# A change to a kernel

A Trainium2 kernel in raw Bass. Each change is traced through the code before it is run; then its result is given, and at the end why.

## The inputs

From the reference program:

~~~python
kernel_name = 'mk_gps_d1_gnn_r8_85a073'
~~~

The reference program's inputs, by name, type and shape:

~~~text
x: float32 [1250, 1024]
src: int32 [41250]
dst: int32 [41250]
L0_gnn_W: float32 [1024, 1024]
L0_gnn_b: float32 [1024]
L0_mix_Wq: float32 [1024, 1024]
L0_mix_bq: float32 [1024]
L0_mix_Wk: float32 [1024, 1024]
L0_mix_bk: float32 [1024]
L0_mix_Wv: float32 [1024, 1024]
L0_mix_bv: float32 [1024]
L0_mix_Wo: float32 [1024, 1024]
L0_mix_bo: float32 [1024]
L0_ffn_w1_w: float32 [512, 1024]
L0_ffn_w1_s: float32 [512]
L0_ffn_w2_w: float32 [512, 1024]
L0_ffn_w2_s: float32 [512]
L0_ffn_h1_w: float32 [512, 512]
L0_ffn_h1_s: float32 [512]
L0_ffn_h2_w: float32 [512, 512]
L0_ffn_h2_s: float32 [512]
L0_ffn_w3_w: float32 [1024, 512]
L0_ffn_w3_s: float32 [1024]
~~~

## The kernel

This version passes the check below. Parts that the changes do not touch are left out, as marked.

~~~python
from contextlib import ExitStack
import concourse.bass as bass
from concourse import mybir
F32 = mybir.dt.float32
F32R = mybir.dt.float32r
BF16 = mybir.dt.bfloat16
F16 = mybir.dt.float16
I32 = mybir.dt.int32
U16 = mybir.dt.uint16
I16 = mybir.dt.int16
ALU = mybir.AluOpType
ACT = mybir.ActivationFunctionType
AX = mybir.AxisListType
RMAX = bass.bass_isa.ReduceOp.max
P = 128
N = 1250
D = 1024
HID = 512
E = 41250
NT = -(-N // P)
KD = D // P
KH = HID // P
HALF = 512
NCH = -(-E // P)
ROWL = 328
STATIC_CHUNKS = 3
CAPACITY = STATIC_CHUNKS * P
LAST_FIRST = P * ROWL - CAPACITY
EXTRA_CHUNKS = 2
EX_COL = 64
OH_BUFS = 4
KEY_BUFS = 4
LOADED = 7
WIN = 10
WCOLS = WIN * NT
WPT = -(-P // WIN)
NWIN = (NT - 1) * WPT - (-(N - (NT - 1) * P) // WIN)
KEY_SLOTS = STATIC_CHUNKS * WPT + 1
ROW_COLS = ROWL + 2
# ... lines 40 to 47 stand in the diff
LO_POOL = 10
LO_DVE = 40
SECOND = 64
BY_HAND = (*range(66, 72), *range(74, 80))
LO_FIRST = (3, 5, 7)
WO_BUFS = 4
PH_BUFS = 3
XR_BUFS = 3
EXACT_COUNT = 4096
LN_EPS = 1e-5
DEN_EPS = 1e-6
NEVER = 2000
KV0, Q0, G0, M0, A0, B0, C0, D0, E0 = 0, 32, 48, 64, 72, 80, 88, 92, 96
NSLICE = 104
MIX_ORDER = [4, 5, 6, 7, 8, 9, 3, 2, 1, 0]
EARLY = [(f, o, 369) for o in (512, 881) for f in range(KD)]
LATE = [(f, o, 256) for o in (256, 0) for f in range(KD)]
PIECES = EARLY + LATE
LATE_BUFS = 4
def pieces_of(t):
    return range(2 * t, 2 * t + 2) if t < len(EARLY) // 2 else range(0)
def pieces_before(t):
    return len(EARLY) + (0 if t >= 4 else KD if t >= 2 else 2 * KD)
def tile_of(i):
    return i if i < NT else MIX_ORDER[i - NT]
GATED = [(f, c) for c in (2, 1, 0) for f in range(2)] + [(2 + f, c) for c in range(3) for f in range(2)]
def rows(t):
    return min(P, N - t * P)
def q_chunk(i):
    s, r = divmod(i, 12)
    return 4 * s + r % 4, r // 4
def units():
    u = [("kv", s, t) for s in range(4) for t in range(NT)]
    u += [("q", 0, 0), ("z", 0)]
    u += [("q", *q_chunk(i)) for i in range(1, 24)]
    u += [("h", 0, t) for t in range(NT)]
    u += [("h", 1, t) for t in range(NT)]
    u += [("m", 0, p) for p in range(KD)]
    u += [("agg", half, t) for t in range(NT) for half in range(2)]
    for g in range(2):
        u += [("mix", 0, MIX_ORDER[g])] + [("m", 1, 4 * g + p) for p in range(4)]
    u += [("mix", 0, MIX_ORDER[2])] + [("mix", 1, t) for t in MIX_ORDER[:3]]
    u += [("mix", half, t) for t in MIX_ORDER[3:] for half in range(2)]
    for f, c in GATED:
        u += [("a", f, c), ("b", f, c)]
    u += [("g1", f, c) for c in range(3) for f in range(KH)]
    u += [("g2", f, c) for c in range(3) for f in range(KH)]
# ... lines 95 to 118 left out
def build(nc, x, src_rows, dst_rows, wslices, wo, bkv, bq, gb, bo, scales, w3s, out):
    with ExitStack() as ctx:
        def sb(name, shape, dt, where=ctx):
            return where.enter_context(nc.sbuf_tensor(name, shape, dt))
        def sem(name):
            return ctx.enter_context(nc.semaphore(name))
        PS = ctx.enter_context(nc.psum_tensor("PS", [P, 8, 512], F32))
        act_t = sb("act_t", [P, 2, KD, N], F32R)
        ring = sb("ring", [P, RING, 2, 512], F32R)
        stage = sb("stage", [P, STAGE_B, 512], F32)
        ident = sb("ident", [P, P], F32)
        ones = sb("ones", [P, P], F32)
        st_blk = sb("st_blk", [P, KD, P], F32)
        dinv = sb("dinv", [P, NT], F32)
        deg = sb("deg", [P, 4, NT], F32)
        bq_sb = sb("bq_sb", [P, KD], F32)
        scl = sb("scl", [P, 4, KH], F32)
        cmx = sb("cmx", [P, 16], F32)
        stats = sb("stats", [P, 2, 12], F32)
        eps_sb = cmx[:, 15:16]
        mv = sb("mv", [P, 2, 2], F32)
        ln = sb("ln", [P, 2, 6], F32)
        big_i = sb("big_i", [P, 1], I32)
        more_i = sb("more_i", [P, 1], I32)
        bounds = sb("bounds", [P, NWIN], I32)
        with ExitStack() as r1:
            stage_x = sb("stage_x", [P, STAGE_A - STAGE_B, 512], F32, r1)
        wo_sb = sb("wo_sb", [P, WO_BUFS, 512], F32)
        ph_in = sb("ph_in", [P, PH_BUFS, 418], F32)
        with ExitStack() as r2:
            oh_src = sb("oh_src", [P, OH_BUFS, STATIC_CHUNKS, P, 2], BF16, r2)
            oh_dst = sb("oh_dst", [P, OH_BUFS, STATIC_CHUNKS, WCOLS, 2], BF16, r2)
            iota_2 = sb("iota_2", [P, P, 2], I16, r2)
            kraw = sb("kraw", [P, KEY_BUFS, WPT, STATIC_CHUNKS, 2], F32, r2)
            key_off = sb("key_off", [P, NWIN, 2], I16, r2)
            ex_src = sb("ex_src", [P, EXTRA_CHUNKS, P], BF16, r2)
            ex_dst = sb("ex_dst", [P, EXTRA_CHUNKS, WCOLS], BF16, r2)
            ctile = sb("ctile", [P, 2, NT, P], U16, r2)
            keys = sb("keys", [P, ROWL + EXTRA_CHUNKS, 2], F32, r2)
            kcur = sb("kcur", [P, 2, 2, KEY_SLOTS], I16, r2)
            cadd = sb("cadd", [P, 8, P], U16, r2)
            kb = sb("kb", [P, 2, 256], F32, r2)
            vt = sb("vt", [P, 2, 256], F32, r2)
            kmin = sb("kmin", [P, 2, 256], F32, r2)
            kexp = sb("kexp", [P, 2, 256], F32, r2)
            phik = sb("phik", [P, 2, 256], F32, r2)
            ksum = sb("ksum", [P, D], F32, r2)
            iota_c = sb("iota_c", [P, P], F16, r2)
# ... lines 167 to 174 stand in the diff
            m1 = sb("m1", [P, 2, KD, 512], F32R, r2)
            bo_sb = sb("bo_sb", [P, D], F32, r2)
        hid_t = sb("hid_t", [P, 2, KH, N], F32R)
        sb("pad2", [P, 2 * NT * 512 - 2 * KH * N], F32)
        with ExitStack() as r3:
            xrow = sb("xrow", [P, 2, D], F32, r3)
            xn = sb("xn", [P, 2, D], F32, r3)
            e_src = sb("e_src", [P, ROWL], I32, r3)
            e_dst = sb("e_dst", [P, ROWL + 1], I32, r3)
            e_hi = sb("e_hi", [P, ROWL], I32, r3)
            d_row = sb("d_row", [P, ROW_COLS], F32, r3)
            below = sb("below", [P, ROWL], F32, r3)
            row_of = sb("row_of", [P, NWIN + 1], F32, r3)
            thr = sb("thr", [P, NT * WPT], F32, r3)
            thr_g = sb("thr_g", [P, 1], F32, r3)
            first_d = sb("first_d", [P, 1], F32, r3)
            unsorted = sb("unsorted", [P, 1], F32, r3)
            start_g = sb("start_g", [P, 1], F32, r3)
            starts = sb("starts", [P, NWIN + 1], F32, r3)
            sizes = sb("sizes", [P, NWIN + 2], F32, r3)
            iota_i = sb("iota_i", [P, P], I32, r3)
            kvb = sb("kvb", [P, 2, 512], F32, r3)
        with ExitStack() as r3:
            z_hl = sb("z_hl", [P, 2, 2, 32], F32R, r3)
# ... lines 199 to 205 stand in the diff
            cf = sb("cf", [P, 2, NT, P], F32R, r3)
            clo = sb("clo", [P, NT, P], F32R, r3)
            xh = sb("xh", [P, 2, 512], F32, r3)
            gt = sb("gt", [P, 512], F32, r3)
            gb_sb = sb("gb_sb", [P, 2, 512], F32, r3)
        xr = sb("xr", [P, XR_BUFS, D], F32)
        xn2 = sb("xn2", [P, 2, D], F32)
        sil = sb("sil", [P, 2, 418], F32)
        hb = sb("hb", [P, 2, 418], F32)
        w3s_sb = sb("w3s_sb", [P, D], F32)
        rec_d = nc.dram_tensor("rec_d", [6, 4, 2, 418], F32, kind="Internal").ap()
        phin_d = nc.dram_tensor("phin_d", [KD, P, N], F32, kind="Internal").ap()
        keys_d = nc.dram_tensor("keys_d", [P * ROWL, 2], F32, kind="Internal").ap()
        ct_d = nc.dram_tensor("ct_d", [NT, P, NT * P], U16, kind="Internal").ap()
        x1_d = nc.dram_tensor("x1_d", [N, D], F32, kind="Internal").ap()
        x2_d = nc.dram_tensor("x2_d", [N, D], F32, kind="Internal").ap()
        acc_full = sem("acc_full")
        acc_free = [sem(f"acc_free{b}") for b in range(NBANK)]
        stage_in = [sem(f"stage_in{i}") for i in range(STAGE_A)]
        w_hi = sem("w_hi")
        w_ready = sem("w_ready")
        w_used = sem("w_used")
        consts = sem("consts")
        edges_in = sem("edges_in")
        small_in = sem("small_in")
        x_in = [sem(f"x_in{i}") for i in range(2)]
        kvb_in = [sem(f"kvb_in{i}") for i in range(2)]
        var_ready = sem("var_ready")
        std_ready = sem("std_ready")
        xn_first = sem("xn_first")
        rstd_ready = sem("rstd_ready")
        xn_ready = sem("xn_ready")
        tr_done = sem("tr_done")
        tr_hi = sem("tr_hi")
        tr_lo = sem("tr_lo")
        rows_known = sem("rows_known")
        rows_got = sem("rows_got")
        starts_known = sem("starts_known")
        starts_got = sem("starts_got")
        keys_stored = sem("keys_stored")
        ex_cleared = sem("ex_cleared")
        bounds_ready = sem("bounds_ready")
        keys_ready = sem("keys_ready")
        keys_got = [sem(f"keys_got{i}") for i in range(NT)]
        kcur_ready = sem("kcur_ready")
        kmin_ready = sem("kmin_ready")
# ... lines 252 to 274 left out
        rec_stored = sem("rec_stored")
# ... lines 276 to 278 left out
        phin_ready = sem("phin_ready")
        phin_stored = [sem(f"phin_stored{i}") for i in range(PHI_BUFS)]
# ... lines 281 to 299 left out
        ph_late = [sem(f"ph_late{i}") for i in range(LATE_BUFS)]
        ph_hi = sem("ph_hi")
        ph_lo = sem("ph_lo")
        xr_in = [sem(f"xr_in{i}") for i in range(XR_BUFS)]
        x2_stored = [sem(f"x2_stored{i}") for i in range(XR_BUFS)]
        w3s_in = sem("w3s_in")
        hid_hi = sem("hid_hi")
        hid_lo = sem("hid_lo")
        g_hi = sem("g_hi")
        g_lo = sem("g_lo")
        y_in = [sem(f"y_in{i}") for i in range(XR_BUFS)]
        y_ready = sem("y_ready")
        y_stored = [sem(f"y_stored{i}") for i in range(XR_BUFS)]
        dve_chain = sem("dve_chain")
        pool_chain = sem("pool_chain")
        def tr_bank(i):
            return 3 if i >= NT and i % 2 else 5
        def bank(i):
            return i % NBANK
        def wait_read(eng, i):
            eng.wait_ge(acc_free[bank(i)], i // NBANK + 1)
        def wait_full(eng, i):
            eng.wait_ge(acc_full, i + 1)
        def slice_ready(k):
            return k + 1 if k < M0 else k + 1 - KD
        def wait_released(eng, k):
            if k in (A0 - RING, A0 - RING + 1):
                wait_full(eng, UNIT["agg", 1, NT - 1])
            elif k in SLAB_END:
                wait_full(eng, SLAB_END[k])
            else:
                eng.wait_ge(w_used, k + 1 - sum(e < k for e in SLAB_END))
        def slot(k):
            return k % RING if k < M0 else (k - KD) % RING
        def hs1(hl, t):
            if t < NT - 2:
                k, o = 4 * (t % 2), t // 2 * P
                return act_t[0:rows(t), hl, k:k + 4, o:o + P]
            return ring[0:rows(t), 4 + t - (NT - 2), hl, :].rearrange("p (a b) -> p a b", a=4)
        def piece_in(i):
            n = PIECES[i][2]
            if i < len(EARLY):
                return ph_in[:, i % PH_BUFS, 0:n]
            j = (i - len(EARLY)) % LATE_BUFS
            return ph_in[:].rearrange("p a b -> p (a b)")[:, n * j:n * j + n]
        def as_rows(ap, half):
            return ap.rearrange("p (a b) -> p a b", a=4) if half else ap
        def h_rows(half, hl, t):
            return hs1(hl, t) if half else hs[0:rows(t), hl, t, :]
        slices = list(range(M0)) + list(range(A0, NSLICE))
        def stage_slot(n):
            return n % STAGE_A if n < SECOND else (n - SECOND) % STAGE_A
        stage_uses = [[n for n in range(len(slices)) if stage_slot(n) == i] for i in range(STAGE_A)]
        def stage_buf(n):
            i = stage_slot(n)
            return stage[:, i, :] if i < STAGE_B else stage_x[:, i - STAGE_B, :]
        def loads_freed_by(n):
            uses = stage_uses[stage_slot(n)]
            i = uses.index(n) + 1
            return [m for m in uses[i:i + 1] if not n < SECOND <= m or stage_slot(m) < STAGE_B]
        def weight_hi(eng, copy, n):
            k = slices[n]
            i = stage_slot(n)
            eng.wait_ge(stage_in[i], 16 * (stage_uses[i].index(n) + 1))
            if k >= RING:
                wait_released(eng, k - RING)
            copy(ring[:, slot(k), 0, :], stage_buf(n)).then_inc(w_hi, 1)
        def weight_lo(eng, n):
            k = slices[n]
            eng.wait_ge(w_hi, n + 1)
            if n:
                eng.wait_ge(w_ready, n)
            eng.tensor_tensor(ring[:, slot(k), 1, :], stage_buf(n),
                              ring[:, slot(k), 0, :].bitcast(F32), ALU.subtract).then_inc(w_ready, 1)
        def xrows(d, t):
            return d[t * P:t * P + rows(t), :]
        block = ctx.enter_context(nc.Block())
        @block.sync
        def _(sp):
            sp.dma_start(xrow[:, 0, :], xrows(x, 0)).then_inc(x_in[0], 16)
            sp.dma_start(xrow[:, 1, :], xrows(x, 1)).then_inc(x_in[1], 16)
            sp.dma_start(e_src[:], src_rows).then_inc(edges_in, 16)
            sp.dma_start(e_dst[:], dst_rows).then_inc(edges_in, 16)
            for s in range(2):
                sp.dma_start(kvb[:, s, :], bkv[s:s + 1, :].to_broadcast([P, 512])).then_inc(kvb_in[s], 16)
            sp.dma_start(bq_sb[:], bq).then_inc(small_in, 16)
            sp.dma_start(scl[:], scales).then_inc(small_in, 16)
            for t in range(2, NT):
                sp.wait_ge(xn_ready, t - 1)
                sp.dma_start(xrow[0:rows(t), t % 2, :], xrows(x, t)).then_inc(x_in[t % 2], 16)
            def kvb_load(s):
                sp.wait_ge(s_done, (NT + 1) * (s - 1))
                sp.dma_start(kvb[:, s % 2, :], bkv[s:s + 1, :].to_broadcast([P, 512])).then_inc(kvb_in[s % 2], 16)
            def phin_store(i):
                f, c = q_chunk(i)
                o, n = CHUNKS[c]
                sp.wait_ge(phin_ready, i + 1)
                sp.dma_start(phin_d[f, :, o:o + n], phiq[:, i % PHI_BUFS, 0:n]).then_inc(phin_stored[i % PHI_BUFS], 16)
            def rec_store(g):
                n = CHUNKS[g % 3][1]
                sp.wait_ge(rec_ready, g + 1)
                sp.dma_start(rec_d[g].rearrange("a b n -> (a b) n")[:, 0:n], rec[0:8, 0:n]).then_inc(rec_stored, 16)
            def rec_spread(g, j):
                n = CHUNKS[g % 3][1]
                sp.wait_ge(rec_stored, 16 * (g + 1))
                if g >= 1:
                    sp.wait_ge(phin_ready, 4 * (g - 1) + j + 1)
                for h in range(2):
                    sp.dma_start(rec_all[64 * h:64 * h + 64, j, 0:n],
                                 rec_d[g, j, h:h + 1, 0:n].to_broadcast([64, n])).then_inc(rec_in[j], 16)
            def keys_load(dt):
                if dt == 0:
                    sp.wait_ge(bounds_ready, 1)
                    sp.wait_ge(keys_stored, 16)
                if dt >= KEY_BUFS:
                    sp.wait_ge(kcur_ready, dt - KEY_BUFS + 1)
                for j in range(0, groups_of(dt), LOADED):
                    w = WPT * dt + j
                    m = min(LOADED, groups_of(dt) - j)
                    _, firsts = nc.values_load_multi_w_load_instructions(bounds[0:1, w:w + m], engines=[mybir.EngineType.SP],
                                                                         min_val=0, max_val=LAST_FIRST)
                    for i, first in enumerate(firsts):
                        sp.dma_start(kraw[:, dt % KEY_BUFS, j + i],
                                     keys_d[bass.ds(first, CAPACITY), :].rearrange("(p c) k -> p c k", p=P)).then_inc(keys_got[dt], 16)
            sp.wait_ge(keys_ready, 1)
            sp.dma_start(keys_d.rearrange("(p c) k -> p (c k)", p=P),
                         keys[:, 0:ROWL].rearrange("p c k -> p (c k)")).then_inc(keys_stored, 16)
            for dt in range(KEY_BUFS):
                keys_load(dt)
            for step in range(64):
                if step in (NT + 1, 2 * NT + 1):
                    kvb_load(step // NT + 1)
                for dt in (tile_ended(step - 1) if step >= 1 else []):
                    sp.wait_ge(ct_ready, dt + 1)
# ... lines 434 to 450 stand in the diff
                sp.wait_ge(ct_stored[b], 16 * NT // 2)
            def xh_load(i):
                t, half = divmod(i, 2)
                if i >= 2:
                    sp.wait_ge(x1_stored[half], 16 * t)
                sp.dma_start(xh[0:rows(t), half, :],
                             x[t * P:t * P + rows(t), half * 512:half * 512 + 512]).then_inc(xh_in[half], 16)
            def wo_load(i):
                half, p = divmod(i, KD)
                if i >= WO_BUFS:
                    wait_full(sp, UNIT["m", (i - WO_BUFS) // KD, (i - WO_BUFS) % KD])
                sp.dma_start(wo_sb[:, i % WO_BUFS, :], wo[p, :, half * 512:half * 512 + 512]).then_inc(wo_in[i % WO_BUFS], 16)
            def ph_load(i):
                f, o, n = PIECES[i]
                j = i - len(EARLY)
                if j >= LATE_BUFS:
                    sp.wait_ge(ph_lo, i - LATE_BUFS + 1)
                elif j >= 0:
                    sp.wait_ge(ph_lo, len(EARLY))
                elif i >= PH_BUFS:
                    sp.wait_ge(ph_lo, i - PH_BUFS + 1)
                sp.dma_start(piece_in(i), phin_d[f, :, o:o + n]).then_inc(
                    ph_late[j % LATE_BUFS] if j >= 0 else ph_loaded[i % PH_BUFS], 16)
            def xr_load(j):
                t, b = MIX_ORDER[j], j % XR_BUFS
                if j >= XR_BUFS:
                    sp.wait_ge(x2_stored[b], 16 * (j // XR_BUFS))
                    sp.wait_ge(xn_ready, NT + j - XR_BUFS + 1)
                sp.dma_start(xr[0:rows(t), b, :], xrows(x1_d, t)).then_inc(xr_in[b], 16)
            sp.dma_start(gb_sb[:].rearrange("p a b -> p (a b)"), gb.to_broadcast([P, D])).then_inc(gb_in, 16)
            xh_load(0)
            xh_load(1)
            sp.wait_ge(w_ready, HI_ACT)
            for p in range(WO_BUFS):
                wo_load(p)
            for j in range(PH_BUFS):
                ph_load(j)
            for p in range(WO_BUFS, KD):
                wo_load(p)
            for i in range(2 * NT):
                t, half = divmod(i, 2)
                if half == 0:
                    for j in pieces_of(t):
                        if j + PH_BUFS < len(EARLY):
                            ph_load(j + PH_BUFS)
                    if t == NT - 2:
# ... lines 497 to 501 left out
                if i == 2 * NT - 1:
                    wait_full(sp, UNIT["agg", 1, NT - 1])
                    sp.wait_ge(clo_ready, NT)
                    for b in range(2):
                        sp.wait_ge(x1_stored[b], 16 * (MIX_ORDER[XR_BUFS - 1] + 1))
                    xr_load(0)
                    sp.dma_start(bo_sb[:], bo.to_broadcast([P, D])).then_inc(bo_in, 16)
                    for j in range(1, XR_BUFS):
# ... lines 510 to 520 left out
            for j, t in enumerate(MIX_ORDER):
                wait_read(sp, UNIT["mix", 1, t])
                sp.dma_start(xrows(x2_d, t), xr[0:rows(t), j % XR_BUFS, :]).then_inc(x2_stored[j % XR_BUFS], 16)
# ... lines 524 to 526 left out
                if j + XR_BUFS < NT:
                    xr_load(j + XR_BUFS)
            def y_load(t):
                if t >= XR_BUFS:
                    sp.wait_ge(y_stored[t % XR_BUFS], 16 * (t // XR_BUFS))
                sp.dma_start(xr[0:rows(t), t % XR_BUFS, :], xrows(x2_d, t)).then_inc(y_in[t % XR_BUFS], 16)
            for b in range(XR_BUFS):
                sp.wait_ge(x2_stored[b], 16 * len(range(b, NT, XR_BUFS)))
            sp.wait_ge(xn_ready, 2 * NT)
            for t in range(XR_BUFS):
                y_load(t)
            for t in range(NT):
                if t == NT - 1:
                    for h in range(2):
                        sp.wait_ge(y_ready, 2 * t + 1 + h)
                        sp.dma_start(xrows(out, t)[:, 512 * h:512 * h + 512],
                                     xr[0:rows(t), t % XR_BUFS, 512 * h:512 * h + 512]).then_inc(y_stored[t % XR_BUFS], 16)
                else:
                    sp.wait_ge(y_ready, 2 * t + 2)
                    sp.dma_start(xrows(out, t), xr[0:rows(t), t % XR_BUFS, :]).then_inc(y_stored[t % XR_BUFS], 16)
                if t + XR_BUFS < NT:
                    y_load(t + XR_BUFS)
            for b in range(XR_BUFS):
                sp.wait_ge(y_stored[b], 16 * (len(range(b, NT, XR_BUFS)) + (b == (NT - 1) % XR_BUFS)))
        @block.gpsimd
        def _(pool):
# ... lines 553 to 597 left out
            for b in range(PHI_BUFS):
                pool.wait_ge(phin_stored[b], 16 * len(range(b, 24, PHI_BUFS)))
# ... lines 600 to 616 left out
        def _(act):
# ... lines 618 to 621 left out
            def ln_apply(i):
# ... lines 623 to 629 left out
                else:
                    to, of = xn2[0:r, i % 2, :], xr[0:r, (i - NT) % XR_BUFS, :]
# ... lines 632 to 684 left out
                for w in counted[:2]:
                    adj_out(w)
                act.wait_ge(kmin_ready, step + 1)
                nc.scalar.activation(kexp[0:r, step % 2, :], kmin[0:r, step % 2, :], ACT.Exp).then_inc(kexp_ready, 1)
                u = UNIT["kv", step // NT, step % NT]
                if step >= 2:
                    act.wait_ge(s_done, sums_of(step - 2))
                nc.scalar.activation(vt[0:r, step % 2, :], PS[0:r, bank(u), 256:512],
                                     ACT.Copy).then_inc(acc_free[bank(u)], 1)
                if step < 7:
                    ln_root(step + 3)
                for w in counted[2:]:
                    adj_out(w)
                if step % NT == NT - 1:
                    for n in range(step // NT * KD + 16, step // NT * KD + 18):
                        hi(n)
            act.wait_ge(consts, 3)
            s_ps = PS[:, 3:5, :].rearrange("p a (b c) -> p (a b) c", c=P)
            def sums_out():
                act.wait_ge(s_done, sums_of(39))
                for g in range(2):
                    o = slice(64 * g, 64 * g + 64)
                    nc.scalar.activation(st_blk[o, :, o], s_ps[o, :, o], ACT.Copy).then_inc(st_ready, 1)
                u = UNIT["z", 0]
                wait_full(act, u)
                act.wait_ge(z_cleared, 1)
                for g in range(2):
                    o = slice(64 * g, 64 * g + 64)
                    ins = nc.scalar.activation(z_hl[o, 0, :, g:g + 31:10], PS[o, bank(u), 0:KD].rearrange("p (a b) -> p a b", a=2), ACT.Copy)
                ins.then_inc(z_hi, 1)
            def den_copy(g):
                n = CHUNKS[g % 3][1]
                act.wait_ge(phi_used, 4 * (g + 1))
                if g >= 1:
                    act.wait_ge(rec_stored, 16 * g)
                nc.scalar.activation(rec[0:8, 0:n], PS[0:8, 3 + g % 2, 0:n], ACT.Identity,
                                     bias=eps_sb[0:8]).then_inc(den_read, 1)
            def phi_split(i):
                n = CHUNKS[q_chunk(i)[1]][1]
                act.wait_ge(phiq_ready, i + 1)
                if i >= 2:
                    act.wait_ge(phi_used, i - 1)
                nc.scalar.activation(phi_hl[:, 0, i % 2, 0:n], phiq[:, i % PHI_BUFS, 0:n], ACT.Copy).then_inc(phi_hi, 1)
            act.wait_ge(small_in, 32)
            for i in range(24):
                f, c = q_chunk(i)
# ... lines 731 to 739 stand in the diff
                    act.wait_ge(phiq_ready, i - 1)
                nc.scalar.activation(qrel[:, i % 2, 0:n], PS[:, bank(u), 0:n], ACT.Relu,
# ... lines 742 to 749 stand in the diff
                u = UNIT["h", half, t]
                wait_full(act, u)
                nc.scalar.activation(h_rows(half, 0, t), as_rows(PS[0:rows(t), bank(u), :], half), ACT.Copy,
                                     scale=dinv[0:rows(t), t:t + 1]).then_inc(hs_hi, 1)
            def cf_out(t):
                act.wait_ge(ctu_in[t % 2], 16 * (t // 2 + 1))
# ... lines 756 to 762 stand in the diff
            for b in range(2):
                act.wait_ge(ct_stored[b], 16 * NT // 2)
            for t in range(NT):
                if t == NT - 1:
                    for n in range(58, HI_ACT):
                        hi(n)
                h_out(0, t)
                if t == 1:
                    den_copy(5)
            for t in range(NT):
                h_out(1, t)
                if t in (4, 6):
                    cf_out((t - 4) // 2)
            def m_out(half, p):
                u = UNIT["m", half, p]
                wait_full(act, u)
                to = m1[:, 0, p, :] if half else ring[:, slot(M0 + p), 0, :]
                nc.scalar.activation(to, PS[:, bank(u), :], ACT.Copy).then_inc(m_hi, 1)
            wait_full(act, UNIT["h", 1, NT - 1])
            for p in range(KD):
                m_out(0, p)
            def ph_split(i):
                f, o, n = PIECES[i]
                j = i - len(EARLY)
                if j >= 0:
                    act.wait_ge(ph_late[j % LATE_BUFS], 16 * (j // LATE_BUFS + 1))
                else:
                    act.wait_ge(ph_loaded[i % PH_BUFS], 16 * (i // PH_BUFS + 1))
                nc.scalar.activation(act_t[:, 0, f, o:o + n], piece_in(i), ACT.Copy).then_inc(ph_hi, 1)
            for t in range(NT):
                for i in pieces_of(t):
                    ph_split(i)
                if t + 2 < NT:
                    cf_out(t + 2)
            wait_full(act, UNIT["agg", 1, NT - 1])
            for i in range(4):
                ph_split(len(EARLY) + i)
            for p in range(KD):
                m_out(1, p)
            for j in range(NT):
                if j == NT - 1:
                    act.wait_ge(w_ready, BY_HAND[0])
                    for n in BY_HAND[0:6]:
                        hi(n)
                ln_root(NT + j)
                if j >= 1:
# ... lines 809 to 829 left out
            for g in range(2):
                for i in range(12):
                    c, f = divmod(i, KH)
# ... lines 833 to 846 left out
        def _(dve):
# ... lines 848 to 852 left out
            def ln_stats(i):
                t = tile_of(i)
                r = rows(t)
                src = xrow[0:r, i % 2, :] if i < NT else xr[0:r, (i - NT) % XR_BUFS, :]
# ... lines 857 to 942 left out
            def window(w):
# ... lines 944 to 950 left out
                def pairs(k, n):
                    at = kcur[:, dt % 2, k, STATIC_CHUNKS * j:STATIC_CHUNKS * j + 2 * a]
                    return at.rearrange("p (a b) -> p a b", b=2).unsqueeze(2).to_broadcast([P, a, n, 2])
# ... lines 954 to 957 left out
            def all_counts(dt, more):
                with dve.If(more > 0):
                    for j in range(groups_of(dt)):
# ... lines 961 to 964 left out
                        with dve.Fori(0, ROWL, EXTRA_CHUNKS) as c:
                            for k in range(EXTRA_CHUNKS):
                                at = bass.ds(c + k, 1)
                                dve.tensor_scalar(ex_src[:, k, :], iota_c[:, 0:P], keys[:, at, 0], None, ALU.is_equal)
                                ins = dve.tensor_scalar(ex_dst[:, k, :], iota_c[:, 0:WCOLS], keys[:, at, 1],
# ... lines 970 to 1007 left out
            for step in range(40):
                s, t = divmod(step, NT)
# ... lines 1010 to 1046 left out
                        if n < LO_DVE:
                            weight_lo(dve, n)
                if t == NT - 1:
                    for n in range(8 * s + 16, 8 * s + 18):
                        if n < LO_DVE:
                            weight_lo(dve, n)
                for dt in (tile_ended(step - 1) if step >= 1 else []):
                    count_tile(dt, dve_more)
                if step == 38:
                    link(dve.tensor_reduce(cmx[:, 11:12], cmx[:, 0:NT], AX.X, ALU.max))
                    dve.tensor_copy(cmx[:, 13:14], cmx[:, 11:12]).then_inc(cmx_ready, 1)
                dve.wait_ge(ksum_ready, step + 1)
            dve.memset(z_hl[:].bitcast(F32), 0.0).then_inc(z_cleared, 1)
            dve.wait_ge(small_in, 32)
            def q_min(i):
                f, c = q_chunk(i)
                n = CHUNKS[c][1]
                u = UNIT["q", f, c]
                wait_full(dve, u)
                dve.tensor_scalar(qmin[:, i % 2, 0:n], PS[:, bank(u), 0:n], bq_sb[:, f:f + 1], 0.0,
                                  ALU.add, ALU.min).then_inc(qmin_ready, 1)
            def q_add(i):
                f, c = q_chunk(i)
                o, n = CHUNKS[c]
                dve.wait_ge(qact_ready, i + 1)
                wait_read(dve, UNIT["q", f, c])
                if i >= PHI_BUFS:
                    dve.wait_ge(phin_stored[i % PHI_BUFS], 16 * (i // PHI_BUFS))
                dve.tensor_tensor(phiq[:, i % PHI_BUFS, 0:n], qmin[:, i % 2, 0:n], qrel[:, i % 2, 0:n],
                                  ALU.add).then_inc(phiq_ready, 1)
            def z_rest():
                u = UNIT["z", 0]
                dve.wait_ge(z_hi, 1)
                for g in range(2):
                    o = slice(64 * g, 64 * g + 64)
                    z_out = dve.tensor_tensor(z_hl[o, 1, :, g:g + 31:10], PS[o, bank(u), 0:KD].rearrange("p (a b) -> p a b", a=2),
                                              z_hl[o, 0, :, g:g + 31:10].bitcast(F32), ALU.subtract)
                z_out.then_inc(acc_free[bank(u)], 1)
            def phi_rest(i):
                n = CHUNKS[q_chunk(i)[1]][1]
                dve.wait_ge(phi_hi, i + 1)
                dve.tensor_tensor(phi_hl[:, 1, i % 2, 0:n], phiq[:, i % PHI_BUFS, 0:n],
                                  phi_hl[:, 0, i % 2, 0:n].bitcast(F32), ALU.subtract).then_inc(phi_lo, 1)
            def den_invert(g):
                n = CHUNKS[g % 3][1]
                dve.wait_ge(den_read, g + 1)
                dve.reciprocal(rec[0:8, 0:n], rec[0:8, 0:n]).then_inc(rec_ready, 1)
            def den_apply(i):
                n = CHUNKS[q_chunk(i)[1]][1]
                dve.wait_ge(rec_in[i % 4], 32 * (i // 4 + 1))
                dve.tensor_tensor(phiq[:, i % PHI_BUFS, 0:n], phiq[:, i % PHI_BUFS, 0:n], rec_all[:, i % 4, 0:n],
                                  ALU.mult).then_inc(phin_ready, 1)
            for i in range(24):
# ... lines 1100 to 1123 stand in the diff
            dve.wait_ge(cmx_all, 1)
            dve.tensor_copy(big_i[:], cmx[:, 12:13]).then_inc(big_ready, 1)
            def h_lo(half, t):
                r = rows(t)
                u = UNIT["h", half, t]
                dve.wait_ge(hs_hi, NT * half + t + 1)
                dve.scalar_tensor_tensor(h_rows(half, 1, t), as_rows(PS[0:r, bank(u), :], half), dinv[0:r, t:t + 1],
                                         h_rows(half, 0, t).bitcast(F32), ALU.mult, ALU.subtract).then_inc(acc_free[bank(u)], 1)
            def c_lo(t):
                dve.wait_ge(cf_ready, t + 1)
                if t >= 1:
                    wait_full(dve, UNIT["agg", 1, t - 1])
                dve.tensor_tensor(clo[:], ctu[:, t % 2], cf[:, t % 2].bitcast(F32), ALU.subtract).then_inc(clo_ready, 1)
            def agg_out(i):
                t, half = divmod(i, 2)
                r = rows(t)
                u = UNIT["agg", half, t]
                wait_full(dve, u)
                dve.wait_ge(gb_in, 16)
                dve.wait_ge(xh_in[half], 16 * (t + 1))
                a = xh[0:r, half, :]
                dve.scalar_tensor_tensor(gt[0:r, :], PS[0:r, bank(u), :], dinv[0:r, t:t + 1], gb_sb[0:r, half, :],
                                         ALU.mult, ALU.add).then_inc(acc_free[bank(u)], 1)
                wait_read(dve, u)
# ... lines 1148 to 1161 stand in the diff
                    c_lo(0)
            def m_lo(half, p):
                u = UNIT["m", half, p]
                dve.wait_ge(m_hi, KD * half + p + 1)
                if half:
                    to, hi = m1[:, 1, p, :], m1[:, 0, p, :]
                else:
                    to, hi = ring[:, slot(M0 + p), 1, :], ring[:, slot(M0 + p), 0, :]
                dve.tensor_tensor(to, PS[:, bank(u), :], hi.bitcast(F32), ALU.subtract).then_inc(acc_free[bank(u)], 1)
            for p in range(KD):
                m_lo(0, p)
            def ph_rest(i):
                f, o, n = PIECES[i]
                dve.wait_ge(ph_hi, i + 1)
                dve.tensor_tensor(act_t[:, 1, f, o:o + n], piece_in(i),
                                  act_t[:, 0, f, o:o + n].bitcast(F32), ALU.subtract).then_inc(ph_lo, 1)
            for t in range(NT):
                for i in pieces_of(t):
                    ph_rest(i)
                agg_out(2 * t)
                agg_out(2 * t + 1)
                if t + 1 < NT:
                    c_lo(t + 1)
            def mix_bias(j):
                r, b = rows(MIX_ORDER[j]), j % XR_BUFS
                dve.wait_ge(bo_in, 16)
                dve.wait_ge(xr_in[b], 16 * (j // XR_BUFS + 1))
                link(dve.tensor_tensor(xr[0:r, b, :], xr[0:r, b, :], bo_sb[0:r, :], ALU.add))
            def mix_out(half, j):
                t = MIX_ORDER[j]
                r = rows(t)
                u = UNIT["mix", half, t]
                wait_full(dve, u)
                dve.wait_ge(xr_in[j % XR_BUFS], 16 * (j // XR_BUFS + 1))
                a = xr[0:r, j % XR_BUFS, 512 * half:512 * half + 512]
                dve.tensor_tensor(a, PS[0:r, bank(u), :], a, ALU.add).then_inc(acc_free[bank(u)], 1)
            for i in range(4):
                ph_rest(len(EARLY) + i)
            for j in range(2):
                mix_out(0, j)
                wait_read(dve, UNIT["mix", 0, MIX_ORDER[j]])
                mix_bias(j)
                for p in range(4 * j, 4 * j + 4):
                    m_lo(1, p)
            mix_out(0, 2)
            wait_read(dve, UNIT["mix", 0, MIX_ORDER[2]])
# ... lines 1208 to 1242 left out
            for j in range(24):
                g, i = divmod(j, 12)
                c, f = divmod(i, KH)
# ... lines 1246 to 1252 left out
            for t in range(NT):
                r = rows(t)
                dve.wait_ge(y_in[t % XR_BUFS], 16 * (t // XR_BUFS + 1))
                for h in range(2):
# ... lines 1257 to 1259 left out
                    dve.tensor_tensor(xn2[0:r, h, 0:512], PS[0:r, bank(u), :], w3s_sb[0:r, o], ALU.mult).then_inc(acc_free[bank(u)], 1)
                    wait_read(dve, u)
                    dve.tensor_tensor(xr[0:r, t % XR_BUFS, o], xr[0:r, t % XR_BUFS, o], xn2[0:r, h, 0:512],
                                      ALU.add).then_inc(y_ready, 1)
        @block.tensor
        def _(pe):
# ... lines 1266 to 1269 left out
            def transpose_tile(i):
                t = tile_of(i)
                r = rows(t)
                src = xn if i < NT else xn2
# ... lines 1274 to 1304 left out
            def kv_sum(step):
                s, t = divmod(step, NT)
# ... lines 1307 to 1326 left out
            def window(w):
# ... lines 1328 to 1333 left out
                for q in range(STATIC_CHUNKS * m):
                    i, c = divmod(q, STATIC_CHUNKS)
# ... lines 1336 to 1366 left out
            for step in range(40):
                s, t = divmod(step, NT)
# ... lines 1369 to 1412 left out
            def denominator(i):
                g, j = divmod(i, 4)
# ... lines 1415 to 1576 left out
~~~

## The check

Each version is built for the chip and then run in the instruction-level simulator with its race detector on. The run must end, and the outputs must be finite and agree with the reference within bounds. A version can fail by a data race, a semaphore race, a deadlock, NaN or inf, wrong values, a read of memory that it has not written, or a refusal by the build. The simulator fills memory that was never written with NaN and refuses most reads of bytes that still belong to an earlier tile.

## Change 1, to the kernel above

~~~diff
--- before.py
+++ after.py
@@ -40,8 +40,9 @@
 THR_COL, FIRST_COL, FLAG_COL = 332, 340, 480
 CHUNKS = [(0, 418), (418, 416), (834, 416)]
 RING = 10
-PHI_BUFS = 9
-PHI_LAG = 8
+PHI_BUFS = 12
+PHI_LAG = 10
+APPLY_BEHIND = {0: (14,), 1: (15,), 2: (16,), 3: (17, 18, 19), 4: (20, 21), 5: (22, 23)}
 STAGE_A = 10
 STAGE_B = 4
 HI_ACT = 64
@@ -167,8 +168,9 @@
             ident_u = sb("ident_u", [P, P], U16, r2)
             csum = sb("csum", [P, 2, P], F32, r2)
         with ExitStack() as r2:
-            sb("pad3", [P, 2 * NT * 512 - 4 * 418], F32, r2)
+            sb("pad3", [P, 2 * NT * 512 - 8 * 418], F32, r2)
             phi_hl = sb("phi_hl", [P, 2, 2, 418], F32R, r2)
+            rec_all = sb("rec_all", [P, 4, 418], F32, r2)
         with ExitStack() as r2:
             hs = sb("hs", [P, 2, NT, 512], F32R, r2)
         with ExitStack() as r2:
@@ -199,7 +201,6 @@
             qmin = sb("qmin", [P, 2, 418], F32, r3)
             qrel = sb("qrel", [P, 2, 418], F32, r3)
             rec = sb("rec", [P, 418], F32, r3)
-            rec_all = sb("rec_all", [P, 4, 418], F32, r3)
             phiq = sb("phiq", [P, PHI_BUFS, 418], F32, r3)
         with ExitStack() as r3:
             ctu = sb("ctu", [P, 2, NT, P], U16, r3)
@@ -434,17 +435,21 @@
                     sp.dma_start(ct_d[dt], ctile[:, dt % 2].rearrange("p a b -> p (a b)")).then_inc(ct_stored[dt % 2], 16)
                     if dt + KEY_BUFS < NT:
                         keys_load(dt + KEY_BUFS)
-            for i in range(24 + PHI_LAG):
-                g, late = divmod(i - 6, 4)
-                if late == 0 and 0 <= g < 6:
+            rec_store(0)
+            for j in range(4):
+                rec_spread(0, j)
+            for k in range(24):
+                phin_store(k)
+                g, at = divmod(k + 3, 4)
+                if k == 15:
+                    rec_store(5)
+                if at == 0 and 1 <= g < 5:
                     rec_store(g)
-                if i >= PHI_LAG:
-                    phin_store(i - PHI_LAG)
-                if late == 0 and 0 <= g < 6:
-                    for j in range(3):
-                        rec_spread(g, j)
-                if late == 1 and 0 <= g < 6:
-                    rec_spread(g, 3)
+                if at == 0 and 1 <= g < 6:
+                    rec_spread(g, 0)
+                    rec_spread(g, 1)
+                if at in (1, 2) and 1 <= g < 6:
+                    rec_spread(g, at + 1)
             for b in range(PHI_BUFS):
                 sp.wait_ge(phin_stored[b], 16 * len(range(b, 24, PHI_BUFS)))
             for b in range(2):
@@ -731,9 +736,9 @@
                 n = CHUNKS[c][1]
                 u = UNIT["q", f, c]
                 if i % 12 == 11:
-                    phi_split(i - 1)
                     for k in range(42 + 8 * (i // 12), 50 + 8 * (i // 12)):
                         hi(k)
+                    phi_split(i - 1)
                 act.wait_ge(qmin_ready, i + 1)
                 nc.scalar.activation(qmin[:, i % 2, 0:n], qmin[:, i % 2, 0:n], ACT.Exp).then_inc(qact_ready, 1)
                 if i >= 2:
@@ -742,8 +747,10 @@
                                      bias=bq_sb[:, f:f + 1]).then_inc(acc_free[bank(u)], 1)
                 if i == 0:
                     sums_out()
-                if i >= 1 and i % 12 != 11:
+                if i >= 1 and i not in (11, 12, 23):
                     phi_split(i - 1)
+                if i % 12 == 11:
+                    phi_split(i)
                 if i >= 5 and i % 4 == 1:
                     den_copy((i - 5) // 4)
             def h_out(half, t):
@@ -756,7 +763,6 @@
                 if t >= 2:
                     wait_full(act, UNIT["agg", 1, t - 2])
                 nc.scalar.activation(cf[:, t % 2], ctu[:, t % 2], ACT.Copy).then_inc(cf_ready, 1)
-            phi_split(23)
             act.wait_ge(deg_copied, 1)
             nc.scalar.activation(deg[:, 1, :], deg[:, 0, :], ACT.Sqrt).then_inc(root_deg, 1)
             act.wait_ge(dinv_ready, 1)
@@ -1100,24 +1106,25 @@
                 q_min(i)
                 if i == 1:
                     z_rest()
-                if i >= 1 and i % 12 != 11:
+                if i >= 1 and i not in (11, 12, 23):
                     phi_rest(i - 1)
-                if i >= 6 and i % 4 == 2:
-                    den_invert((i - 6) // 4)
                 if i >= PHI_LAG:
                     den_apply(i - PHI_LAG)
                 q_add(i)
                 if i % 12 == 10:
-                    phi_rest(i)
                     for n in range(42 + 8 * (i // 12), 50 + 8 * (i // 12)):
                         weight_lo(dve, n)
+                    phi_rest(i)
+                if i % 12 == 11:
+                    phi_rest(i)
+                if i >= 7 and i % 4 == 3:
+                    den_invert((i - 7) // 4)
                 if i == 1:
                     link(dve.memset(deg[:], 1.0))
                     dve.wait_ge(deg_done, NT)
                     last = rows(NT - 1)
                     link(dve.tensor_copy(deg[:, 0, 0:NT - 1], PS[:, 7, 0:NT - 1]))
                     dve.tensor_copy(deg[0:last, 0, NT - 1:NT], PS[0:last, 7, NT - 1:NT]).then_inc(deg_copied, 1)
-            phi_rest(23)
             dve.wait_ge(root_deg, 1)
             newton(deg[:, 0, :], deg[:, 1, :], deg[:, 2, :], deg[:, 3, :], deg[:, 1, :], dinv[:]).then_inc(dinv_ready, 1)
             dve.wait_ge(dinv_ready, 1)
@@ -1148,14 +1155,16 @@
                 dve.scalar_tensor_tensor(a, gt[0:r, :], 0.0, a, ALU.max, ALU.add).then_inc(x1_ready, 1)
                 dve.wait_ge(x1_ready, i + 1)
             for t in range(NT):
+                if t == 6:
+                    dve.wait_ge(phin_ready, 24)
                 if t == NT - 1:
                     for n in range(HI_ACT - 6, HI_ACT):
                         weight_lo(dve, n)
                 h_lo(0, t)
                 if t == 2:
                     den_invert(5)
-                if t < PHI_LAG:
-                    den_apply(24 - PHI_LAG + t)
+                for i in APPLY_BEHIND.get(t, ()):
+                    den_apply(i)
             for t in range(NT):
                 h_lo(1, t)
                 if t == 6:
~~~

### Trace

1. The diff, hunk by hunk.
   - Constants: `PHI_BUFS` 9 to 12, `PHI_LAG` 8 to 10, and a new `APPLY_BEHIND` table.
   - `rec_all` moves from the `r3` overlay to the end of the `pad3` overlay, behind `phi_hl`; `pad3` shrinks.
   - `r3`: `rec_all` goes, so `phiq` starts earlier and has three more slots.
   - SP: new order of `rec_store`, `rec_spread`, `phin_store` (`rec_ready`, `rec_stored`, `rec_in`, `phin_ready`).
   - ACT: `phi_split(10)` and `(22)` go after the `hi` loop; `phi_split(11)` and `(23)` go inside iterations 11 and 23.
   - DVE: matching `phi_rest` moves, `den_invert` at `i % 4 == 3`, a wait on `phin_ready` 24 at `t == 6`, applies 14..23 in the `h_lo(0, t)` loop.

2. Layout of the `hs` overlay, in words per partition. The total is 10240. `pad3` is 10240 - 3344 = 6896, so `phi_hl` is 6896..8567 and `rec_all` 8568..10239, ending where `hs` ends. `hs[:, 1, t]` starts at 5120 + 512t. Tile 3 is 6656..7167 and is the first to touch `phi_hl`; tile 6 is 8192..8703 and is the first to touch `rec_all`. The `hl = 0` half ends at 5119 and touches neither.

3. Does `h_lo(0, 3)` overwrite `phi_hl` while TensorE still reads it? At `t == 2` DVE runs `den_invert(5)`, which waits `den_read` 6. ACT gives that after `act.wait_ge(phi_used, 4 * (g + 1))` = 24. All 24 reads are over before tile 3, and tile 2 ends at 6655, below 6896.

4. Does `h_lo(0, 6)` overwrite `rec_all` early? The table puts 14 at t=0, 15 at 1, 16 at 2, 17..19 at 3, 20 and 21 at 4, 22 and 23 at 5, so every reader is issued before t=6. The Trainium skill warns that queue order on VectorE does not by itself settle hazards between neighbouring instructions. The added `dve.wait_ge(phin_ready, 24)` settles completion, and each apply waited for its `rec_in`, so the DMA writes have landed too.

5. Older tenants of the moved bytes. In the first `r2` overlay the sizes sum to `vt` 26300..28348, then `kmin`, `kexp`, `phik` to 34492, `ksum` to 38588, then `iota_c`, `ident_u`, `csum` to about 40124 bytes (padding aside). `phi_hl` (27584..34272) now meets `vt`, `kmin`, `kexp`, `phik`. ACT's first `phi_split` follows `sums_out`, which waits `s_done` for step 39, so the sums over `vt` and `phik` are finished. `phi_rest(0)` waits `phi_hi`, behind that. `rec_all` meets `ksum` and `csum`; its first write needs `rec_ready` 1 from DVE trip 7, after `deg_done` at trip 1 and after ACT's `wait_full` of unit z. SP has also passed its `ct_ready` waits. No reader is visibly left.

6. `phiq` in `r3`: z_hl 512 + qmin 3344 + qrel 3344 + rec 1672 = 8872; twelve slots end at 28936 bytes, where the old end was 30608. It shrinks, so space is no issue. It lies over `xn`, the edge buffers and `kvb`; the use of `xn` and the edge buffers belongs to the phase before `q_add(0)`. The third `r3` group is loaded after the final `phin_stored` waits, whose counts use `len(range(b, 24, PHI_BUFS))` = 2 on both SP and Pool.

7. Can SP and DVE block each other? DVE trips give `den_invert` 0..4 at i = 7, 11, 15, 19, 23 and applies 0..13 at i = 10..23.
   - Start: `rec_store(0)` needs trip 7; four spreads follow; apply 0 at trip 10 finds `rec_in[0]` at 32.
   - k=1: store 1 needs trip 11, which also yields apply 1; spreads (1,0), (1,1) need `phin_ready` 1, 2. Apply 4 is at trip 14.
   - k=5: `rec_store(2)` needs trip 15; apply 5 precedes it in that trip. Apply 8 comes at 18.
   - k=13: `rec_store(4)` needs trip 23, which also makes apply 13.
   - k=15: `rec_store(5)` needs apply 15 (t=1) and `den_invert(5)` (t=2). Apply 16 at t=2 needs only spread (4,0), issued at k=13. Spread (4,3) follows `rec_store(5)`, and apply 19 is at t=3.
   - k=17..19: spreads of group 5 need `phin_ready` 17..20, made by t=4; applies 20..23 follow.
   No cycle.

8. Slot reuse: `q_add(12)` waits `phin_stored[0]` 16, apply 0 having run at trip 10; `q_add(23)` waits store 11, applied at trip 21. `rec` is reused under `rec_stored` 16g: `den_copy(3)` at ACT trip 17 needs `rec_store(2)`, trip 15; `den_copy(5)` needs 80, given at k=13.

9. Does `hi(42..49)` before `phi_split(10)` deadlock? `hi(49)` needs slice 39 released, so TensorE must finish q unit 11. If the left-out TensorE loop put denominator 10 before unit 11, it would hang. In ordinary trips `phi_split(i - 1)` already follows the relu of unit i, hence unit i itself, so a uniform loop must put unit i first. The deciding TensorE lines are left out; nothing printed shows an exception for 11 or 23.

10. `phi_split(11)` at the end of ACT trip 11 waits `phi_used` 10, denominator 9. It comes after relu 11 released its bank, one unit later than `phi_split(10)`, which wants denominator 8. The bank limit is therefore no tighter. DVE made `phi_rest(9)` in trip 10 before the weights, so that denominator has its input. The exclusion `(11, 12, 23)` and the explicit calls produce each index 0..23 once, in order, on both engines.

11. Could `rec_spread(4, 3)`, waiting `rec_stored` 80 with store 5 in flight, be met by the wrong increment? The Trainium skill warns of DMAs sharing one semaphore. Here spread (4,0) had already seen 80 on the same queue before store 5 was issued, so all earlier increments had arrived. `rec_in[j]` gets its next pair only after `phin_ready` shows the previous apply done.

12. Weighing: the riskiest new access is the `h_lo(0, 6)` write over `rec_all`, closed by `dve.wait_ge(phin_ready, 24)`; the `phi_hl` overlap is closed by `den_invert(5)` at t=2. The remaining doubt is the hidden TensorE order around units 11 and 23, where a hang would be the failure. The forecast is that the version passes.

Verdict before the run: it passes the check (chance of passing: 83 in 100).

### Result

The version passed the check.

## Why change 1 passed

A near version failed with a data race:

~~~text
RaceCondition: Single-core race (core 0)
WRITE(xr) without proper synchronization with prior op READ(z_hl) which is PE instruction #1740, but this WRITE is only synchronized with PE instructions through #1738. The current op is SDMA packets on HWDGE queue of SP (qSPDynamicHW) engines 0,1,2,3,4,5,6,7,8,9,10,11,12,13,14,15 (#157 on engine 0).
Prior Instruction I-16609 :  PE Matmult out=[dt.float32@PS_set+2048:[[4096, 8], [1, 416]]] in=[dt.float32r@phi_hl_set+1254:[[1672, 128], [1, 416]], dt.float32r@z_hl_set+8:[[128, 128], [1, 8]]] start_tensor_calc=False stop_tensor_calc=False tile_size=(128, 32) tile_position=(0, 0) 
[cut]
~~~

From that version to this one (the hunks that bear on the fault; 2 others are left out):

~~~diff
--- before.py
+++ after.py
@@ -169,6 +169,7 @@
             csum = sb("csum", [P, 2, P], F32, r2)
         with ExitStack() as r2:
-            sb("pad3", [P, 2 * NT * 512 - 4 * 418], F32, r2)
+            sb("pad3", [P, 2 * NT * 512 - 8 * 418], F32, r2)
             phi_hl = sb("phi_hl", [P, 2, 2, 418], F32R, r2)
+            rec_all = sb("rec_all", [P, 4, 418], F32, r2)
         with ExitStack() as r2:
             hs = sb("hs", [P, 2, NT, 512], F32R, r2)
@@ -348,6 +349,4 @@
             return hs1(hl, t) if half else hs[0:rows(t), hl, t, :]
         slices = list(range(M0)) + list(range(A0, NSLICE))
-        def rec_all(j):
-            return xr[:, j, 0:418] if j < XR_BUFS else xn2[:, j - XR_BUFS, 0:418]
         def stage_slot(n):
             return n % STAGE_A if n < SECOND else (n - SECOND) % STAGE_A
@@ -408,5 +407,5 @@
                     sp.wait_ge(phin_ready, 4 * (g - 1) + j + 1)
                 for h in range(2):
-                    sp.dma_start(rec_all(j)[64 * h:64 * h + 64, 0:n],
+                    sp.dma_start(rec_all[64 * h:64 * h + 64, j, 0:n],
                                  rec_d[g, j, h:h + 1, 0:n].to_broadcast([64, n])).then_inc(rec_in[j], 16)
             def keys_load(dt):
@@ -1099,5 +1101,5 @@
                 n = CHUNKS[q_chunk(i)[1]][1]
                 dve.wait_ge(rec_in[i % 4], 32 * (i // 4 + 1))
-                dve.tensor_tensor(phiq[:, i % PHI_BUFS, 0:n], phiq[:, i % PHI_BUFS, 0:n], rec_all(i % 4)[:, 0:n],
+                dve.tensor_tensor(phiq[:, i % PHI_BUFS, 0:n], phiq[:, i % PHI_BUFS, 0:n], rec_all[:, i % 4, 0:n],
                                   ALU.mult).then_inc(phin_ready, 1)
             for i in range(24):
@@ -1154,4 +1156,6 @@
                 dve.wait_ge(x1_ready, i + 1)
             for t in range(NT):
+                if t == 6:
+                    dve.wait_ge(phin_ready, 24)
                 if t == NT - 1:
                     for n in range(HI_ACT - 6, HI_ACT):
~~~

The rule is in the code: buffers opened after an `ExitStack` closes reuse its bytes. `xr` is allocated after the `r3` groups close, so it starts where `z_hl` starts.

The near version put `rec_all(j)` in `xr[:, j, 0:418]` for `j` below `XR_BUFS` (slot 3 went to `xn2`). A spread into slot 0 therefore covers the 128 words of `z_hl`, which the denominator matmuls read until the end. The message says this: `WRITE(xr)` by an SP DMA against `READ(z_hl)`, PE instruction #1740, synchronized only through #1738. The matmul writes PS word 2048, bank 4, so its group is odd. Likely it is denominator 5 (`phi_hl_set+1254`, `z_hl_set+8`) against the first spread, which `rec_ready` orders behind group 0 and, through `phi_rest(6)` in the same DVE trip and the `phi_used` wait of `phi_split(6)`, behind denominator 4, but not behind denominator 5.

Here `rec_all` has words 8568..10239 of the `pad3` overlay, clear of `z_hl`. Its new neighbour in time is `hs`: `h_lo(0, 6)` writes words 8192..8703. That is the place where the new layout could most easily break. All applies stand before it, and `dve.wait_ge(phin_ready, 24)` makes their reads complete, with the spreads' DMAs already awaited through `rec_in`. `phi_hl` is first met by `h_lo(0, 3)`, behind `den_invert(5)` and so `phi_used` 24.

A version with the new placement but without that wait was not run.

On a chip. No chip run of this version is shown, and a pass in the simulator leaves that open.

The trace in hindsight. The forecast was right. Steps 2 to 4 decided it: the word map and the two waits, `den_read` 6 before tile 3 and `phin_ready` 24 before tile 6. Step 5 is short of the full list: `rec_all` starts at byte 34272, so it also covers the end of `phik`, then `iota_c` and `ident_u`. Its "No reader is visibly left" rests on unprinted lines, as does step 6's claim that the older `r3` buffers are finished. Step 9 rested on the left-out TensorE order, and said so; the pass settles that no hang follows, and that the detector found no unordered tenant.

To carry over. When a scratch buffer moves into another overlay, list in words every buffer that shares its new bytes, and for each find the wait or explicit drain that completes its last read and its last write before the first write of the next tenant, matmul operands and later tenants included.
